# A change to a kernel

A Trainium2 kernel in Tile for eight cores. Each change is traced through the code before it is run; then its result is given, and at the end why.

## The inputs

From the reference program:

~~~python
kernel_name = 'mk_decoder_preln_d1_seqx_r4_4f6002'
~~~

The reference program's inputs, by name, type and shape, before any split over the cores:

~~~text
x: bfloat16 [4, 512, 256]
ctx_1024: bfloat16 [4, 64, 256]
L0_attn_Wq: bfloat16 [256, 256]
L0_attn_bq: bfloat16 [256]
L0_attn_Wk: bfloat16 [256, 256]
L0_attn_bk: bfloat16 [256]
L0_attn_Wv: bfloat16 [256, 256]
L0_attn_bv: bfloat16 [256]
L0_attn_Wo: bfloat16 [256, 256]
L0_attn_bo: bfloat16 [256]
L0_xattn_Wq: bfloat16 [256, 256]
L0_xattn_bq: bfloat16 [256]
L0_xattn_Wk: bfloat16 [256, 256]
L0_xattn_bk: bfloat16 [256]
L0_xattn_Wv: bfloat16 [256, 256]
L0_xattn_bv: bfloat16 [256]
L0_xattn_Wo: bfloat16 [256, 256]
L0_xattn_bo: bfloat16 [256]
L0_ffn_gate_w: bfloat16 [256, 32]
L0_ffn_shared_gate_w: bfloat16 [256, 512]
L0_ffn_shared_up_w: bfloat16 [256, 512]
L0_ffn_shared_down_w: bfloat16 [512, 256]
L0_ffn_routed_gate_w: bfloat16 [32, 256, 512]
L0_ffn_routed_up_w: bfloat16 [32, 256, 512]
L0_ffn_routed_down_w: bfloat16 [32, 512, 256]
~~~

## The kernel

This version passes the check below.

~~~python
import numpy as np
from concourse import bass, mybir
from concourse.kernels.custom_comms.mesh import tile_mesh_allgather_device
bf = mybir.dt.bfloat16
f16 = mybir.dt.float16
f32 = mybir.dt.float32
i32 = mybir.dt.int32
u32 = mybir.dt.uint32
ALU = mybir.AluOpType
ACT = mybir.ActivationFunctionType
AX = mybir.AxisListType
GROUPS = [list(range(8))]
BIG = 20000.0
def input_shard_spec():
    eight = ("core_a", "core_b", "hbm")
    return {
        "x": (("core_a", "core_b"), None, None),
        "ctx_1024": (("core_a", "core_b"), None, None),
        "L0_ffn_routed_gate_w": (eight, None, None),
        "L0_ffn_routed_up_w": (eight, None, None),
        "L0_ffn_routed_down_w": (eight, None, None),
    }
def _tables():
    p = np.arange(128)
    h = np.zeros((128, 348), np.float16)
    e = np.arange(32)
    h[:, 316:348] = 1024 * (e % 4) + 128 * (e // 4)
    h[:, 0:128] = np.eye(128)
    h[:, 128:160] = np.arange(32)
    h[:, 160:168] = np.arange(8)[None, :] * 128 + p[:, None]
    h[112:, 185] = BIG
    h[:, 188:316] = np.arange(1, 129)
    koh = np.zeros((16, 512), np.float16)
    blkind = np.zeros((128, 4, 128), np.float16)
    for kt in range(4):
        row = 8 * (kt // 2) + p // 16
        koh[row, kt * 128 + p] = 1
        blkind[p, kt, row] = 1
    koh[0] = 1
    q = np.arange(256)
    blkq = 8 * (q // 128) + (q % 128) // 16
    pen = (-BIG * (np.arange(16)[:, None] > blkq[None, :])).astype(np.float16)
    g = np.zeros((128, 128 + 512 + 256 + 8), np.float16)
    g[:, 0:128] = p[:, None] < p[None, :]
    g[:, 128:640] = blkind.reshape(128, 512)
    g[:16, 640:896] = pen < 0
    g[:, 896:904] = p[:, None] // 16 == np.arange(8)[None, :]
    core = np.zeros((8, 128, 9), np.float32)
    core[:, :, 0:8] = np.arange(8)[None, :] <= np.arange(8)[:, None, None]
    core[:, :, 8] = 4.0 * np.arange(8)[:, None]
    sel = np.zeros((16, 8, 128), np.float16)
    for i in range(16):
        sel[i, i // 2, 64 * (i % 2):64 * (i % 2) + 64] = 1
    return {"sel": sel, "first": h, "second": g, "koh": koh, "pen": pen, "core": core}
def kernel(tc, ins, outs):
    nc = tc.nc
    V, S, G, PE, SP = nc.vector, nc.scalar, nc.gpsimd, nc.tensor, nc.sync
    out = outs[0]
    T = {k: nc.inline_tensor(v, name="tb_" + k) for k, v in _tables().items()}
    with (
        tc.sbuf_pool(name="cst", bufs=1) as cp,
        tc.sbuf_pool(name="wk", bufs=2) as wk,
        tc.psum_pool(name="ps", bufs=3) as pp,
    ):
        def bank(tag, dt=f32):
            bufs = {"a": 2, "b": 2, "c": 2, "o0": 1, "o1": 1}[tag]
            n = 512 if dt == f32 else 1024
            return pp.tile([128, n], dt, name="bk" + tag, tag=tag, bufs=bufs)
        def load(name, shape, dt, src, eng=None):
            tl = cp.tile(shape, dt, name=name)
            (eng or SP).dma_start(out=tl[:], in_=src)
            return tl
        S.preload_act_table_set("exp_and_others")
        warm = cp.tile([128, 512], f16, name="warm")
        V.memset(warm[:], 0.0)
        wps = bank("b")
        for i in range(9):
            PE.matmul(wps[:], lhsT=warm[:, 0:128], rhs=warm[:], start=True, stop=True)
        X = cp.tile([128, 2, 2, 256], bf, name="X")
        xv = ins["x"][0].rearrange("(t p two) d -> p t two d", t=2, two=2)
        W = {}
        def load_w(a, m, eng):
            W[a, m] = load(f"w_{a}{m}", [128, 2, 256], bf, ins[f"L0_{a}_{m}"].rearrange("(c p) i -> p c i", p=128), eng)
        SP.dma_start(out=X[:, 0], in_=xv[:, 0])
        first = load("first", [128, 348], f16, T["first"][:], S)
        base32 = first[:, 316:348]
        SP.dma_start(out=X[:, 1], in_=xv[:, 1])
        load_w("attn", "Wk", S)
        load_w("attn", "Wq", SP)
        load_w("attn", "Wv", S)
        ident16 = first[:, 0:128]
        iota32 = first[:, 128:160]
        tokid = first[:, 160:168]
        negz = first[:, 184:186]
        iota128 = first[:, 188:316]
        ident32 = cp.tile([128, 128], f32, name="ident32")
        V.tensor_copy(ident32[:], ident16)
        identb = cp.tile([128, 128], bf, name="identb")
        G.tensor_copy(identb[:], ident16)
        bcol = {}
        for a in ("attn", "xattn"):
            for m in ("bk", "bq", "bv"):
                tb = cp.tile([128, 2], bf, name=f"bb_{a}{m}")
                G.dma_start(out=tb[:], in_=ins[f"L0_{a}_{m}"].rearrange("(c p) -> p c", p=128))
                tl = cp.tile([128, 2], f32, name=f"b_{a}{m}")
                G.tensor_scalar_mul(tl[:], tb[:], 0.25 if m == "bq" else 1.0)
                bcol[a, m] = tl
        brow = {}
        for a in ("attn", "xattn"):
            tl = cp.tile([128, 256], bf, name=f"bo_{a}")
            G.dma_start(out=tl[:], in_=ins[f"L0_{a}_bo"][:].partition_broadcast(128))
            brow[a] = tl
        Qp = cp.tile([128, 2, 8, 256], f16, name="Qp")
        Kst = cp.tile([128, 8, 512], f16, name="Kst")
        V.memset(Qp[64:128, 0], 0.0)
        G.memset(Qp[0:64, 1], 0.0)
        for e in range(2):
            SP.dma_start(out=Qp[64 * e:64 * e + 16, e], in_=T["pen"][:].unsqueeze(1).broadcast_to((16, 8, 256)))
            SP.dma_start(out=Kst[64 * e:64 * e + 16], in_=T["koh"][:].unsqueeze(1).broadcast_to((16, 8, 512)))
        sel = cp.tile([128, 8, 128], f16, name="sel")
        G.memset(sel[:], 0.0)
        SP.dma_start(out=sel[0:16], in_=T["sel"][:])
        nmt = cp.tile([128, 2, 128], f16, name="nmt")
        G.memset(nmt[:], 0.0)
        NM = cp.tile([128, 2, 8, 128], f16, name="NM")
        G.memset(NM[:], 0.0)
        negz32 = cp.tile([128, 2], f32, name="negz32")
        G.tensor_copy(negz32[:], negz)
        def stats(src):
            n = len(src)
            st = wk.tile([128, n, 6], f32, name=f"st{n}", bufs=4)
            mv = wk.tile([128, n, 2], f32, name=f"mv{n}", bufs=4)
            for t in range(n):
                V.bn_stats(st[:, t, :], src[t])
                V.bn_aggr(mv[:, t, :], st[:, t, :])
            ve = wk.tile([128, n], f32, name=f"ve{n}", bufs=4)
            V.tensor_scalar(ve[:], mv[:, :, 1], 1e-5, 256.0, ALU.add, ALU.mult)
            y = wk.tile([128, n], f32, name=f"ry{n}", bufs=4)
            V.tensor_scalar(y[:].bitcast(i32), ve[:].bitcast(i32), -0.5, 1597463007.0, ALU.mult, ALU.add)
            a = wk.tile([128, n], f32, name=f"ra{n}", bufs=4)
            for c in (3.0, 12.0):
                if n == 1:
                    V.scalar_tensor_tensor(a[:], y[:], ve[:], y[:], ALU.mult, ALU.mult)
                else:
                    V.tensor_tensor(a[:], y[:], ve[:], ALU.mult)
                    V.tensor_tensor(a[:], a[:], y[:], ALU.mult)
                V.scalar_tensor_tensor(y[:], a[:], -c, y[:], ALU.add, ALU.mult)
                if c == 3.0:
                    yield
            return mv, y
        def layernorm(src, h):
            mv, r = yield from stats(src)
            for t in range(len(src)):
                V.tensor_scalar(h[:, t, :], src[t], mv[:, t, 0:1], r[:, t:t + 1], ALU.subtract, ALU.mult)
            return mv, r
        def weight_t(a, m, scale=1.0):
            wt = cp.tile([128, 2, 256], bf, name=f"wt_{a}{m}")
            ps = bank("b", bf)
            for ic in range(2):
                for oc in range(2):
                    PE.transpose(ps[:, ic * 256 + oc * 128: ic * 256 + oc * 128 + 128], W[a, m][:, oc, ic * 128:(ic + 1) * 128], identb[:])
            S.activation(wt[:].rearrange("p c o -> p (c o)"), ps[:, 0:512], ACT.Copy, scale=scale)
            return wt
        WkT = weight_t("attn", "Wk")
        WqT = weight_t("attn", "Wq", 0.25)
        WvT = weight_t("attn", "Wv")
        hT = [cp.tile([128, 2, 2, 2, 128], f16, name=f"h1T{z}") for z in range(2)]
        for t in range(2):
            h1 = wk.tile([128, 2, 256], f32, name="h1")
            for _ in layernorm([X[:, t, 0], X[:, t, 1]], h1):
                pass
            ps = bank("a")
            for ic in range(2):
                for two in range(2):
                    PE.transpose(ps[:, (2 * ic + two) * 128:(2 * ic + two + 1) * 128], h1[:, two, ic * 128:(ic + 1) * 128], ident32[:])
            p4 = ps[:].rearrange("p (c w q) -> p c (w q)", c=2, w=2)
            S.activation(hT[0][:, :, t].rearrange("p c w q -> p c (w q)"), p4, ACT.Copy)
            V.tensor_tensor(hT[1][:, :, t].rearrange("p c w q -> p c (w q)"), p4, hT[0][:, :, t].rearrange("p c w q -> p c (w q)"), ALU.subtract)
        par = PE.partition_id() % 2
        kd = nc.dram_tensor("kd", [2, 128, 2, 512], f16)
        qd = nc.dram_tensor("qd", [2, 128, 2, 256], f16)
        khl = cp.tile([128, 2, 2, 512], f16, name="khl")
        qhl = cp.tile([128, 2, 2, 256], f16, name="qhl")
        for oc in range(2):
            psk = bank("b")
            for t in range(2):
                n = 0
                for ic in range(2):
                    for hl in range(2):
                        PE.matmul(psk[:, t * 256:(t + 1) * 256], lhsT=WkT[:, ic, oc * 128:(oc + 1) * 128], rhs=hT[hl][:, ic, t].rearrange("p w q -> p (w q)"), start=n == 0, stop=n == 3)
                        n += 1
            S.activation(khl[:, oc, 0], psk[:], ACT.Identity, bias=bcol["attn", "bk"][:, oc:oc + 1])
            V.scalar_tensor_tensor(khl[:, oc, 1], psk[:], bcol["attn", "bk"][:, oc:oc + 1], khl[:, oc, 0], ALU.add, ALU.subtract)
        SP.dma_start(out=kd[:].rearrange("c p r f -> p c r f"), in_=khl[:])
        for oc in range(2):
            psq = bank("a")
            n = 0
            for ic in range(2):
                for hl in range(2):
                    PE.matmul(psq[:, 0:256], lhsT=WqT[:, ic, oc * 128:(oc + 1) * 128], rhs=hT[hl][:, ic, :, bass.ds(par, 1), :].rearrange("p t o q -> p t (o q)"), start=n == 0, stop=n == 3)
                    n += 1
            S.activation(qhl[:, oc, 1], psq[:, 0:256], ACT.Identity, bias=bcol["attn", "bq"][:, oc:oc + 1])
            V.scalar_tensor_tensor(qhl[:, oc, 0], psq[:, 0:256], bcol["attn", "bq"][:, oc:oc + 1], qhl[:, oc, 1], ALU.add, ALU.subtract)
        SP.dma_start(out=qd[:].rearrange("c p r f -> p c r f"), in_=qhl[:])
        for e in range(2):
            SP.dma_start(out=Kst[64 * e + 16:64 * e + 48], in_=kd[e].rearrange("(h d) r f -> (d r) h f", d=16))
            SP.dma_start(out=Kst[64 * e + 48:64 * e + 64], in_=kd[e, :, 0].rearrange("(h d) f -> d h f", d=16))
        for e in range(2):
            SP.dma_start(out=Qp[64 * e + 16:64 * e + 48, e], in_=qd[e].rearrange("(h d) r f -> (d r) h f", d=16))
            SP.dma_start(out=Qp[64 * e + 48:64 * e + 64, e], in_=qd[e, :, 1].rearrange("(h d) f -> d h f", d=16))
        pid = SP.partition_id()
        Xo = cp.tile([128, 2, 1, 256], bf, name="Xo")
        SP.dma_start(out=Xo[:], in_=xv[:, :, bass.ds(pid % 2, 1), :])
        second = load("second", [128, 904], f16, T["second"][:])
        tri16 = second[:, 0:128]
        blkind = second[:, 128:640].rearrange("p (k b) -> p k b", k=4)
        cmask = second[:, 640:896]
        hmask = second[:, 896:904]
        load_w("attn", "Wo", SP)
        load_w("xattn", "Wk", SP)
        load_w("xattn", "Wv", SP)
        ctxs = load("ctxs", [64, 256], bf, ins["ctx_1024"][0])
        load_w("xattn", "Wq", SP)
        load_w("xattn", "Wo", SP)
        gatew = load("gatew", [128, 2, 32], bf, ins["L0_ffn_gate_w"].rearrange("(c p) e -> p c e", p=128))
        core = load("core", [128, 9], f32, T["core"][bass.ds(pid, 1)].rearrange("o p t -> (o p) t"))
        rle = core[:, 0:8]
        c4 = core[:, 8:9]
        sg = load("sg", [128, 2, 512], bf, ins["L0_ffn_shared_gate_w"].rearrange("(c p) e -> p c e", p=128))
        su = load("su", [128, 2, 512], bf, ins["L0_ffn_shared_up_w"].rearrange("(c p) e -> p c e", p=128))
        sd = load("sd", [128, 4, 256], bf, ins["L0_ffn_shared_down_w"].rearrange("(c p) e -> p c e", p=128))
        rg = load("rg", [128, 4, 2, 512], bf, ins["L0_ffn_routed_gate_w"].rearrange("e (c p) i -> p e c i", p=128))
        ru = load("ru", [128, 4, 2, 512], bf, ins["L0_ffn_routed_up_w"].rearrange("e (c p) i -> p e c i", p=128))
        rd = load("rd", [128, 4, 4, 256], bf, ins["L0_ffn_routed_down_w"].rearrange("e (c p) i -> p e c i", p=128))
        Va = cp.tile([128, 4, 16, 17], f16, name="Va")
        G.memset(Va[:, :, :, 16:17], 1.0)
        for t in range(2):
            psv = bank("a")
            for two in range(2):
                n = 0
                for ic in range(2):
                    for hl in range(2):
                        PE.matmul(psv[:, two * 256:(two + 1) * 256], lhsT=hT[hl][:, ic, t, two, :], rhs=WvT[:, ic, :], start=n == 0, stop=n == 3)
                        n += 1
            V.tensor_copy(Va[:, 2 * t:2 * t + 2, :, 0:16], psv[:].rearrange("p (t h d) -> p t h d", t=2, h=16))
        psb = bank("a")
        for kt in range(4):
            PE.matmul(psb[:, 0:272], lhsT=blkind[:, kt, :], rhs=Va[:, kt].rearrange("p h d -> p (h d)"), start=kt == 0, stop=kt == 3)
        Vb = cp.tile([128, 272], f16, name="Vb")
        S.activation(Vb[:], psb[:, 0:272], ACT.Copy)
        SV = cp.tile([128, 2, 272], f32, name="SV")
        for t in range(2):
            pss = bank("a")
            PE.matmul(pss[:, 0:272], lhsT=cmask[:, t * 128:(t + 1) * 128], rhs=Vb[:], start=True, stop=True)
            S.activation(SV[:, t, :], pss[:, 0:272], ACT.Copy)
        def out_const(a, wt):
            bvb = cp.tile([128, 2, 128], bf, name="bvb" + a)
            for ic in range(2):
                G.tensor_scalar(bvb[:, ic, :], ones16[:], bcol[a, "bv"][:, ic:ic + 1], None, ALU.mult)
            ps = bank("c")
            for ic in range(2):
                PE.matmul(ps[:, 0:256], lhsT=bvb[:, ic, :], rhs=wt[:, ic, :], start=ic == 0, stop=ic == 1)
            r = cp.tile([128, 256], f32, name="oc" + a)
            V.tensor_tensor(r[:], ps[:, 0:256], brow[a][:], ALU.add)
            return r
        ones16 = cp.tile([128, 128], f16, name="ones16")
        G.memset(ones16[:], 1.0)
        WoT = weight_t("attn", "Wo")
        XkT = weight_t("xattn", "Wk")
        XvT = weight_t("xattn", "Wv")
        XqT = weight_t("xattn", "Wq", 0.25)
        XoT = weight_t("xattn", "Wo")
        oc1 = out_const("attn", WoT)
        oc2 = out_const("xattn", XoT)
        xb = cp.tile([128, 2, 256], f32, name="xb")
        for t in range(2):
            G.tensor_tensor(xb[:, t], Xo[:, t, 0], oc1[:], ALU.add)
        cT = cp.tile([128, 2, 2, 64], bf, name="cT")
        psc = bank("b", bf)
        for ic in range(2):
            PE.transpose(psc[:, ic * 64:ic * 64 + 64], ctxs[:, ic * 128:(ic + 1) * 128], identb[0:64, 0:64])
        for r in range(2):
            V.tensor_copy(cT[:, :, r, :], psc[:, 0:128].rearrange("p (c k) -> p c k", c=2))
        psk = bank("b")
        for oc in range(2):
            for ic in range(2):
                PE.matmul(psk[:, oc * 64:oc * 64 + 64], lhsT=XkT[:, ic, oc * 128:(oc + 1) * 128], rhs=cT[:, ic, 0, :], start=ic == 0, stop=ic == 1)
        k2s = cp.tile([128, 2, 2, 64], f16, name="k2s")
        K2 = cp.tile([128, 2, 2, 8, 64], f16, name="K2")
        for oc in range(2):
            S.activation(k2s[:, 0, oc], psk[:, oc * 64:oc * 64 + 64], ACT.Identity, bias=bcol["xattn", "bk"][:, oc:oc + 1])
            V.scalar_tensor_tensor(k2s[:, 1, oc], psk[:, oc * 64:oc * 64 + 64], bcol["xattn", "bk"][:, oc:oc + 1], k2s[:, 0, oc], ALU.add, ALU.subtract)
            for hl in range(2):
                G.tensor_tensor(K2[:, hl, oc], k2s[:, hl, oc].unsqueeze(1).broadcast_to((128, 8, 64)), hmask.unsqueeze(2).broadcast_to((128, 8, 64)), ALU.mult)
        V2 = cp.tile([128, 8, 2, 17], f16, name="V2")
        G.memset(V2[:], 0.0)
        G.memset(V2[0:64, :, 0, 16:17], 1.0)
        G.memset(V2[64:128, :, 1, 16:17], 1.0)
        psv = bank("b")
        for ic in range(2):
            PE.matmul(psv[:, 0:256], lhsT=cT[:, ic].rearrange("p r k -> p (r k)"), rhs=XvT[:, ic, :], start=ic == 0, stop=ic == 1)
        pv4 = psv[:, 0:256].rearrange("p (j e d) -> p j e d", j=8, e=2)
        for e in range(2):
            V.tensor_copy(V2[64 * e:64 * e + 64, :, e, 0:16], pv4[64 * e:64 * e + 64, :, e, :])
        x1 = cp.tile([128, 2, 256], f32, name="x1")
        x1b = cp.tile([128, 2, 256], f32, name="x1b")
        x2 = cp.tile([128, 2, 256], f32, name="x2")
        x3 = cp.tile([128, 2, 256], f32, name="x3")
        h3 = cp.tile([128, 2, 256], f32, name="h3")
        h3T = cp.tile([128, 2, 2, 128], f16, name="h3T")
        eix = cp.tile([128, 2, 8], u32, name="eix")
        meta = cp.tile([128, 2, 8], u32, name="meta")
        yall = cp.tile([128, 2, 8, 256], bf, name="yall")
        agx = [nc.dram_tensor(f"agx{t}", [1024, 256], bf) for t in range(2)]
        ret = [nc.dram_tensor(f"ret{t}", [4, 8, 128, 256], bf) for t in range(2)]
        gsum = cp.tile([128, 32], f32, name="gsum")
        psg = bank("c")
        for ic in range(2):
            PE.matmul(psg[:, 0:32], lhsT=ones16[:], rhs=gatew[:, ic, :], start=ic == 0, stop=ic == 1)
        V.tensor_scalar(gsum[:], psg[:, 0:32], -1.0, None, ALU.mult)
        O = [bank("o0"), bank("o1")]
        def max_units():
            late = None
            for t in range(2):
                q = slice(128 * t, 128 * t + 128)
                for g in range(4):
                    mx = wk.tile([128, 2, 2], f32, name="mx", bufs=3)
                    for u in range(2 + 2 * t):
                        if t == 0:
                            j = 2 * g + u
                            s0 = bank("a")
                            for e in range(2):
                                PE.matmul(s0[:, e * 256:(e + 1) * 256], lhsT=Qp[:, e, j, q], rhs=Kst[:, j, 0:256], start=True, stop=True)
                            V.reduce_max(mx[:, u, :], s0[:].rearrange("p (e k) -> p e k", e=2), axis=AX.X)
                        else:
                            j, e = 2 * g + u // 2, u % 2
                            s1 = bank("a")
                            PE.matmul(s1[:], lhsT=Qp[:, e, j, q], rhs=Kst[:, j, :], start=True, stop=True)
                            V.reduce_max(mx[:, u // 2, e:e + 1], s1[:], axis=AX.X)
                        if late:
                            late()
                            late = None
                        yield
                    V.tensor_scalar(NM[:, t, 2 * g:2 * g + 2, 0:128:64], mx[:], -1.0, negz32[:, t:t + 1], ALU.mult, ALU.min)
                    def late(t=t, g=g, q=q):
                        ps = bank("c" if t == 0 else "b", f16)
                        for i in range(2):
                            PE.transpose(ps[:, i * 128:(i + 1) * 128], NM[:, t, 2 * g + i, :], ident16)
                        for e in range(2):
                            S.activation(Qp[64 * e:64 * e + 1, e, 2 * g:2 * g + 2, q], ps[64 * e:64 * e + 1, 0:256].rearrange("p (j q) -> p j q", j=2), ACT.Copy)
            late()
            yield
        def attention_units():
            pv = None
            for t in range(2):
                q = slice(128 * t, 128 * t + 128)
                for j in range(8):
                    for e in ((None,), (0, 1))[t]:
                        b = bank("b")
                        if t == 0:
                            b4 = b[:].rearrange("p (k e q) -> p k e q", k=2, e=2)
                            for n in range(4):
                                PE.matmul(b4[:, n % 2, n // 2], lhsT=Kst[:, j, (n % 2) * 128:(n % 2) * 128 + 128], rhs=Qp[:, n // 2, j, q], start=n == 0, stop=n == 3)
                        else:
                            for kt in range(4):
                                PE.matmul(b[:, kt * 128:(kt + 1) * 128], lhsT=Kst[:, j, kt * 128:(kt + 1) * 128], rhs=Qp[:, e, j, q], start=kt == 0, stop=kt == 3)
                        pT = wk.tile([128, 512], f16, name="pT", bufs=3)
                        S.activation(pT[:], b[:], ACT.Exp)
                        if pv:
                            pv()
                        def pv(t=t, j=j, e=e, pT=pT):
                            for ee in (0, 1) if t == 0 else (e,):
                                h = j + 8 * ee
                                nk = 2 + 2 * t
                                for kt in range(nk):
                                    c = kt * 256 + ee * 128 if t == 0 else kt * 128
                                    PE.matmul(O[t][:, h * 17:h * 17 + 17], lhsT=pT[:, c:c + 128], rhs=Va[:, kt, h, :], start=kt == 0, stop=kt == nk - 1)
                        yield
            pv()
            yield
        ex = [None, None]
        def masked_part(t):
            E = cp.tile([128, 16], f32, name=f"E{t}")
            S.activation(E[:].rearrange("p (e j) -> p j e", j=8), NM[:, t, :, 0:128:64], ACT.Exp)
            ex[t] = cp.tile([128, 16, 17], f32, name=f"ex{t}")
            G.tensor_tensor(ex[t][:], SV[:, t].rearrange("p (h d) -> p h d", h=16), E[:].unsqueeze(2).broadcast_to((128, 16, 17)), ALU.mult)
        def split(t, src, tag, box):
            hi = wk.tile([128, 2, 128], f16, name=f"hi{t}")
            lo = wk.tile([128, 2, 128], f16, name=f"lo{t}")
            ps = bank(tag)
            for ic in range(2):
                PE.transpose(ps[:, ic * 128:(ic + 1) * 128], src[:, ic * 128:(ic + 1) * 128], ident32[:])
            p3 = ps[:, 0:256].rearrange("p (c q) -> p c q", c=2)
            yield
            S.activation(hi[:], p3, ACT.Copy)
            yield
            V.tensor_tensor(lo[:], p3, hi[:], ALU.subtract)
            box[:] = [hi, lo]
        def times(ps, z, wt):
            n = 0
            for x in z:
                for ic in range(2):
                    PE.matmul(ps, lhsT=x[:, ic], rhs=wt[:, ic, :], start=n == 0, stop=n == 3)
                    n += 1
        def chain(t):
            A, Bk = ("c", "c") if t == 0 else ("a", "b")
            z = []
            tot = wk.tile([128, 16, 17], f32, name=f"tot{t}")
            V.tensor_tensor(tot[:], O[t][:, 0:272].rearrange("p (h d) -> p h d", h=16), ex[t][:], ALU.add)
            rc = wk.tile([128, 16], f32, name=f"rc{t}")
            V.reciprocal(rc[:], tot[:, :, 16])
            cx = wk.tile([128, 256], f32, name=f"cx{t}")
            V.tensor_tensor(cx[:].rearrange("p (h d) -> p h d", h=16), tot[:, :, 0:16], rc[:].unsqueeze(2).broadcast_to((128, 16, 16)), ALU.mult)
            yield
            yield from split(t, cx, A, z)
            yield
            ps = bank(Bk)
            times(ps[:, 0:256], z, WoT)
            yield
            V.tensor_tensor(x1[:, t], ps[:, 0:256], xb[:, t], ALU.add)
            h2 = wk.tile([128, 1, 256], f32, name=f"h2{t}")
            yield from layernorm([x1[:, t]], h2)
            yield
            yield from split(t, h2[:, 0], A, z)
            G.tensor_tensor(x1b[:, t], x1[:, t], oc2[:], ALU.add)
            yield
            q2 = wk.tile([128, 2, 2, 128], f16, name=f"q2{t}")
            psq = bank(Bk)
            for oc in range(2):
                n = 0
                for x in z:
                    for ic in range(2):
                        PE.matmul(psq[:, oc * 128:(oc + 1) * 128], lhsT=XqT[:, ic, oc * 128:(oc + 1) * 128], rhs=x[:, ic], start=n == 0, stop=n == 3)
                        n += 1
            yield
            bq = bcol["xattn", "bq"]
            for oc in range(2):
                S.activation(q2[:, 0, oc], psq[:, oc * 128:(oc + 1) * 128], ACT.Identity, bias=bq[:, oc:oc + 1])
            yield
            mx = wk.tile([128, 16], f32, name=f"mx2{t}")
            ss = []
            for oc in range(2):
                ss.append(bank(A))
                PE.matmul(ss[oc][:], lhsT=q2[:, 0, oc], rhs=K2[:, 0, oc].rearrange("p h k -> p (h k)"), start=True, stop=True)
                V.scalar_tensor_tensor(q2[:, 1, oc], psq[:, oc * 128:(oc + 1) * 128], bq[:, oc:oc + 1], q2[:, 0, oc], ALU.add, ALU.subtract)
            yield
            V.reduce_max(mx[:, 0:8], ss[0][:].rearrange("p (h k) -> p h k", h=8), axis=AX.X)
            yield
            V.reduce_max(mx[:, 8:16], ss[1][:].rearrange("p (h k) -> p h k", h=8), axis=AX.X)
            def scores(oc, b):
                for j in range(4):
                    n = j
                    for a, c in ((0, 0), (0, 1), (1, 0)):
                        PE.matmul(b[:, j * 128:(j + 1) * 128], lhsT=K2[:, a, oc, 2 * j:2 * j + 2, :].rearrange("p h k -> p (h k)"), rhs=q2[:, c, oc], start=n == 0, stop=False)
                        n += 1
            def shift(oc, b):
                for j in range(4):
                    PE.matmul(b[:, j * 128:(j + 1) * 128], lhsT=sel[:, oc * 4 + j, :], rhs=nmt[:, t], start=False, stop=j == 3)
                p2 = wk.tile([128, 512], f16, name=f"p2{t}")
                S.activation(p2[:], b[:], ACT.Exp)
                return p2
            def pv2(oc, p2):
                for j in range(4):
                    jj = oc * 4 + j
                    PE.matmul(O2[:, jj * 34:jj * 34 + 34], lhsT=p2[:, j * 128:(j + 1) * 128], rhs=V2[:, jj].rearrange("p e d -> p (e d)"), start=True, stop=True)
            b0 = bank(Bk)
            scores(0, b0)
            nm2 = wk.tile([128, 16], f16, name=f"nm2{t}")
            V.tensor_scalar(nm2[:], mx[:], -1.0, None, ALU.mult)
            yield
            pn = bank(A, f16)
            PE.transpose(pn[0:16, 0:128], nm2[:], ident16)
            V.tensor_copy(nmt[0:16, t, :], pn[0:16, 0:128])
            yield
            O2 = bank(f"o{t}")
            b1 = bank(A)
            scores(1, b1)
            p20 = shift(0, b0)
            yield
            p21 = shift(1, b1)
            yield
            pv2(0, p20)
            yield
            pv2(1, p21)
            yield
            tot2 = O2[:, 0:272].rearrange("p (h d) -> p h d", h=16)
            V.reciprocal(rc[:], tot2[:, :, 16])
            V.tensor_tensor(cx[:].rearrange("p (h d) -> p h d", h=16), tot2[:, :, 0:16], rc[:].unsqueeze(2).broadcast_to((128, 16, 16)), ALU.mult)
            yield
            yield from split(t, cx, A, z)
            yield
            ps = bank(Bk)
            times(ps[:, 0:256], z, XoT)
            yield
            V.tensor_tensor(x2[:, t], ps[:, 0:256], x1b[:, t], ALU.add)
            yield
            yield from split(t, x2[:, t], A, z)
            yield
            psl = bank(Bk)
            times(psl[:, 0:32], z, gatew)
            mv, r = yield from stats([x2[:, t]])
            lc = wk.tile([128, 32], f32, name=f"lc{t}")
            V.scalar_tensor_tensor(lc[:], gsum[:], mv[:, 0, 0:1], psl[:, 0:32], ALU.mult, ALU.add)
            top = wk.tile([128, 8], f32, name=f"top{t}")
            V.max(top[:], lc[:])
            V.max_index(eix[:, t], top[:], lc[:])
            tile_mesh_allgather_device(tc, meta[:, t], eix[:, t, 0:1], "R p t -> S p (R t)", replica_groups=GROUPS, stream=f"m{t}")
            yield
            sc = wk.tile([128, 1], f32, name=f"sc{t}")
            V.tensor_scalar(sc[:], top[:, 0:1], r[:], 0.5, ALU.mult, ALU.mult)
            S.activation(sc[:], sc[:], ACT.Tanh)
            V.tensor_scalar(h3[:, t], x2[:, t], mv[:, 0, 0:1], r[:], ALU.subtract, ALU.mult)
            V.tensor_scalar(sc[:], sc[:], 0.5, 0.5, ALU.mult, ALU.add)
            xs = cp.tile([128, 256], bf, name=f"xs{t}")
            V.tensor_scalar(xs[:], h3[:, t], sc[:], None, ALU.mult)
            tile_mesh_allgather_device(tc, agx[t][:].rearrange("(r p) d -> p r d", p=128), xs[:], "R p d -> S p R d", replica_groups=GROUPS, stream=f"x{t}")
            yield
        def swiglu(t, xT, wg, wu, wd, box):
            pg, pu = bank("b"), bank("c")
            for ps, w in ((pg, wg), (pu, wu)):
                for I in range(4):
                    for ic in range(2):
                        PE.matmul(ps[:, I * 128:(I + 1) * 128], lhsT=w[:, ic, I * 128:(I + 1) * 128], rhs=xT[:, ic], start=ic == 0, stop=ic == 1)
                if ps is pg:
                    th = wk.tile([128, 512], f32, name="th", bufs=3)
                    S.activation(th[:], pg[:], ACT.Tanh, scale=0.5)
                    yield
            V.scalar_tensor_tensor(th[:], th[:], 1.0, pg[:], ALU.add, ALU.mult)
            yield
            act = wk.tile([128, 512], bf, name="act", bufs=3)
            V.tensor_tensor(act[:], th[:], pu[:], ALU.mult)
            yield
            ps = bank("o1")
            for I in range(4):
                PE.matmul(ps[:, 0:256], lhsT=act[:, I * 128:(I + 1) * 128], rhs=wd[:, I, :], start=I == 0, stop=I == 3)
            box[:] = [ps]
            yield
        def shared(t):
            ps = bank("o0")
            for ic in range(2):
                PE.transpose(ps[:, ic * 128:(ic + 1) * 128], h3[:, t, ic * 128:(ic + 1) * 128], ident32[:])
            S.activation(h3T[:, t], ps[:, 0:256].rearrange("p (c q) -> p c q", c=2), ACT.Copy)
            yield
            box = []
            yield from swiglu(t, h3T[:, t], sg, su, sd, box)
            V.scalar_tensor_tensor(x3[:, t], box[0][:, 0:256], 0.5, x2[:, t], ALU.mult, ALU.add)
            yield
        lst = [cp.tile([128, 4], i32, name=f"lst{t}") for t in range(2)]
        ri = [cp.tile([128, 1], i32, name=f"ri{t}") for t in range(2)]
        def lists(t):
            eloc = wk.tile([128, 8], f32, name="eloc")
            V.tensor_scalar(eloc[:], meta[:, t], c4, None, ALU.subtract)
            oh = wk.tile([128, 4, 8], f16, name="oh")
            V.tensor_tensor(oh[:], eloc[:].unsqueeze(1).broadcast_to((128, 4, 8)), iota32[:, 0:4].unsqueeze(2).broadcast_to((128, 4, 8)), ALU.is_equal)
            yield
            cnt = wk.tile([128, 4], f16, name="cnt")
            with nc.allow_low_precision("counts up to 8"):
                V.reduce_sum(cnt[:], oh[:], axis=AX.X)
            pb = bank("o0")
            PE.matmul(pb[:, 0:4], lhsT=tri16, rhs=cnt[:], start=True, stop=True)
            inc = wk.tile([128, 4, 8], f32, name="inc")
            for e in range(4):
                V.tensor_tensor_scan(inc[:, e], ones16[:, 0:8], oh[:, e], 0.0, ALU.mult, ALU.add)
            A = wk.tile([128, 8, 4], f16, name="A")
            V.tensor_tensor(A[:], oh[:].rearrange("p e c -> p c e"), tokid.unsqueeze(2).broadcast_to((128, 8, 4)), ALU.mult)
            yield
            V.tensor_tensor(inc[:], inc[:], pb[:, 0:4].unsqueeze(2).broadcast_to((128, 4, 8)), ALU.add)
            V.tensor_tensor(inc[:], inc[:], oh[:], ALU.mult)
            pos = wk.tile([128, 8], f32, name="pos")
            V.reduce_sum(pos[:], inc[:].rearrange("p e c -> p c e"), axis=AX.X)
            yield
            B = wk.tile([128, 8, 128], f16, name="B")
            pl = bank("o0")
            for c in range(8):
                V.tensor_scalar(B[:, c, :], iota128, pos[:, c:c + 1], None, ALU.is_equal)
                PE.matmul(pl[:, 0:4], lhsT=B[:, c, :], rhs=A[:, c, :], start=c == 0, stop=c == 7)
                if c % 2 == 1:
                    yield
            V.tensor_copy(lst[t][:], pl[:, 0:4])
            yield
        def gathers(t):
            xg = []
            for e in range(4):
                g = wk.tile([128, 256], bf, name="xg", bufs=8)
                G.indirect_dma_start(out=g[:], out_offset=None, in_=agx[t][:], in_offset=bass.IndirectOffsetOnAxis(ap=lst[t][:, e:e + 1].bitcast(u32), axis=0))
                xg.append(g)
            return xg
        def expert(t, e, xg):
            px = bank("o0", bf)
            for ic in range(2):
                PE.transpose(px[:, ic * 128:(ic + 1) * 128], xg[:, ic * 128:(ic + 1) * 128], identb[:])
            xT = wk.tile([128, 2, 128], bf, name="xT", bufs=3)
            S.activation(xT[:].rearrange("p c q -> p (c q)"), px[:, 0:256], ACT.Copy)
            yield
            box = []
            yield from swiglu(t, xT, rg[:, e], ru[:, e], rd[:, e], box)
            ye = wk.tile([128, 256], bf, name="ye", bufs=4)
            S.activation(ye[:], box[0][:, 0:256], ACT.Copy, scale=0.5)
            tile_mesh_allgather_device(tc, ret[t][e].rearrange("r p d -> p r d"), ye[:], "R p d -> S p R d", replica_groups=GROUPS, stream=f"r{t}{e}")
            yield
        def pipeline(gens, lag):
            gens, live, n = list(gens), [], 0
            while gens or live:
                if gens and n % lag == 0:
                    live.append(gens.pop(0))
                n += 1
                live = [g for g in live if next(g, g) is not g]
                yield
        def rows(t):
            own = wk.tile([128, 1], f32, name="own")
            V.tensor_copy(own[:], eix[:, t, 0:1])
            m = wk.tile([128, 8], f32, name="mb")
            V.tensor_copy(m[:], meta[:, t])
            oh = wk.tile([128, 32, 8], f16, name="oh32")
            V.tensor_tensor(oh[:], m[:].unsqueeze(1).broadcast_to((128, 32, 8)), iota32.unsqueeze(2).broadcast_to((128, 32, 8)), ALU.is_equal)
            yield
            cnt = wk.tile([128, 32], f16, name="cnt32")
            with nc.allow_low_precision("counts up to 8"):
                V.reduce_sum(cnt[:], oh[:], axis=AX.X)
            pb = bank("o0")
            PE.matmul(pb[:, 0:32], lhsT=tri16, rhs=cnt[:], start=True, stop=True)
            yield
            sel32 = wk.tile([128, 40], f32, name="sel32")
            pbb = wk.tile([128, 32], f32, name="pbb")
            V.tensor_tensor(pbb[:], pb[:, 0:32], base32, ALU.add)
            V.scalar_tensor_tensor(sel32[:, 0:32], iota32, own[:], pbb[:], ALU.is_equal, ALU.mult)
            V.scalar_tensor_tensor(sel32[:, 32:40], m[:], own[:], rle, ALU.is_equal, ALU.mult)
            pos = wk.tile([128, 1], f32, name="pos1")
            V.reduce_sum(pos[:], sel32[:], axis=AX.X)
            V.tensor_scalar(ri[t][:], pos[:], -1.0, None, ALU.add)
            yield
        def collect(t):
            yg = wk.tile([128, 256], bf, name="yg")
            G.indirect_dma_start(out=yg[:], out_offset=None, in_=ret[t][:].rearrange("e r p d -> (e r p) d"), in_offset=bass.IndirectOffsetOnAxis(ap=ri[t][:].bitcast(u32), axis=0))
            yo = wk.tile([128, 256], bf, name="yo")
            V.tensor_tensor(yo[:], yg[:], x3[:, t], ALU.add)
            tile_mesh_allgather_device(tc, yall[:, t], yo[:], "R p d -> S p R d", replica_groups=GROUPS, stream=f"y{t}")
            for hf in range(2):
                ov = out[2 * hf:2 * hf + 2].rearrange("b (t p two) d -> t p b two d", t=2, two=2)[t]
                (SP, S)[hf].dma_start(out=ov, in_=yall[:, t, 4 * hf:4 * hf + 4].rearrange("p (b two) d -> p b two d", two=2))
        def run(gen, n=10 ** 6):
            for _ in range(n):
                if next(gen, gen) is gen:
                    return False
            return True
        EN = mybir.EngineType
        mu, au, ch0, ch1 = max_units(), attention_units(), chain(0), chain(1)
        run(mu, 5)
        for i in range(8):
            run(au, 1)
            run(mu, 1)
            if i == 4:
                masked_part(0)
        run(au, 1)
        run(ch0)
        run(mu, 1)
        for i in range(15):
            run(au, 1)
            run(mu, 1)
        masked_part(1)
        run(mu)
        run(au)
        run(ch1, 7)
        with tc.manual_schedule(engines={EN.PE, EN.DVE, EN.Activation, EN.Pool}):
            def batch0():
                yield from lists(0)
                xg0 = gathers(0)
                yield from shared(0)
                yield from rows(0)
                yield from pipeline([expert(0, e, xg0[e]) for e in range(4)], 3)
            b0 = batch0()
            run(ch1, 2)
            while run(ch1, 1):
                run(b0, 1)
            run(b0, 6)
            run(lists(1))
            xg1 = gathers(1)
            run(b0, 4)
            run(shared(1))
            run(b0)
            run(rows(1))
            tail = pipeline([expert(1, e, xg1[e]) for e in range(4)], 3)
            run(tail, 5)
            collect(0)
            run(tail)
            collect(1)
~~~

## The check

Each version is built for the chip and then run in the instruction-level simulator with its race detector on. The run must end, and the outputs must be finite and agree with the reference within bounds. A version can fail by a data race, a semaphore race, a deadlock, NaN or inf, wrong values, a read of memory that it has not written, or a refusal by the build. The simulator fills memory that was never written with NaN and refuses most reads of bytes that still belong to an earlier tile. Tile gives a tile its slot at its first write; tiles of one tag take their slots in the order in which the code first writes them, while other ready work may be reordered; a deadlock over slots is found when the kernel is built.

## Change 1, to the kernel above

~~~diff
--- before.py
+++ after.py
@@ -133,6 +133,7 @@
             for t in range(n):
                 V.bn_stats(st[:, t, :], src[t])
                 V.bn_aggr(mv[:, t, :], st[:, t, :])
+            yield mv
             ve = wk.tile([128, n], f32, name=f"ve{n}", bufs=4)
             V.tensor_scalar(ve[:], mv[:, :, 1], 1e-5, 256.0, ALU.add, ALU.mult)
             y = wk.tile([128, n], f32, name=f"ry{n}", bufs=4)
@@ -145,8 +146,6 @@
                     V.tensor_tensor(a[:], y[:], ve[:], ALU.mult)
                     V.tensor_tensor(a[:], a[:], y[:], ALU.mult)
                 V.scalar_tensor_tensor(y[:], a[:], -c, y[:], ALU.add, ALU.mult)
-                if c == 3.0:
-                    yield
             return mv, y
         def layernorm(src, h):
             mv, r = yield from stats(src)
@@ -493,12 +492,13 @@
             times(ps[:, 0:256], z, XoT)
             yield
             V.tensor_tensor(x2[:, t], ps[:, 0:256], x1b[:, t], ALU.add)
-            yield
+            yield ROUTER
             yield from split(t, x2[:, t], A, z)
+            st = stats([x2[:, t]])
+            mv = next(st)
             yield
             psl = bank(Bk)
             times(psl[:, 0:32], z, gatew)
-            mv, r = yield from stats([x2[:, t]])
             lc = wk.tile([128, 32], f32, name=f"lc{t}")
             V.scalar_tensor_tensor(lc[:], gsum[:], mv[:, 0, 0:1], psl[:, 0:32], ALU.mult, ALU.add)
             top = wk.tile([128, 8], f32, name=f"top{t}")
@@ -506,6 +506,11 @@
             V.max_index(eix[:, t], top[:], lc[:])
             tile_mesh_allgather_device(tc, meta[:, t], eix[:, t, 0:1], "R p t -> S p (R t)", replica_groups=GROUPS, stream=f"m{t}")
             yield
+            try:
+                while True:
+                    next(st)
+            except StopIteration as end:
+                r = end.value[1]
             sc = wk.tile([128, 1], f32, name=f"sc{t}")
             V.tensor_scalar(sc[:], top[:, 0:1], r[:], 0.5, ALU.mult, ALU.mult)
             S.activation(sc[:], sc[:], ACT.Tanh)
@@ -643,6 +648,10 @@
                 if next(gen, gen) is gen:
                     return False
             return True
+        def weave(a, b):
+            while run(a, 1):
+                run(b, 1)
+        ROUTER = "router"
         EN = mybir.EngineType
         mu, au, ch0, ch1 = max_units(), attention_units(), chain(0), chain(1)
         run(mu, 5)
@@ -666,21 +675,21 @@
                 yield from lists(0)
                 xg0 = gathers(0)
                 yield from shared(0)
-                yield from rows(0)
                 yield from pipeline([expert(0, e, xg0[e]) for e in range(4)], 3)
             b0 = batch0()
             run(ch1, 2)
-            while run(ch1, 1):
+            while next(ch1) is not ROUTER:
                 run(b0, 1)
-            run(b0, 6)
-            run(lists(1))
+            run(ch1)
+            run(b0, 3)
+            run(rows(0))
+            weave(lists(1), b0)
             xg1 = gathers(1)
-            run(b0, 4)
+            run(b0)
             run(shared(1))
-            run(b0)
             run(rows(1))
             tail = pipeline([expert(1, e, xg1[e]) for e in range(4)], 3)
-            run(tail, 5)
+            run(tail, 8)
             collect(0)
             run(tail)
             collect(1)
~~~

### Trace

1. The diff in order.
 - `stats`: adds `yield mv` after the bn_aggr loop and drops the yield at `c == 3.0`. It touches wk tags `st`, `mv`, `ve`, `ry`, `ra`.
 - `chain`: `yield ROUTER` after x2. `st = stats([x2[:, t]])` is advanced once before `psl`, and finished after the `m{t}` allgather.
 - `weave(a, b)`: one step of a, then one of b, until a ends. `ROUTER` is a string.
 - `batch0`: `yield from rows(0)` leaves it.
 - Driver: the ch1 loop stops at ROUTER, then `run(ch1)`, `run(b0, 3)`, `run(rows(0))`, `weave(lists(1), b0)`, gathers, `run(b0)`, `run(shared(1))`, and `run(tail, 8)` instead of 5. It touches the PSUM tags o0 (1 buf), o1 (1 buf), a, b and c (2 bufs each).

2. Stats. `yield mv` hands the tile out after `V.bn_aggr` is emitted. `layernorm` still gets `return mv, y` through `yield from`, and the early callers discard yielded values. In `chain`, `mv = next(st)` gives the tile that `lc` reads through `mv[:, 0, 0:1]`, already written. The `while True: next(st)` then raises StopIteration with value `(mv, y)`, so `r = end.value[1]` is y. All of `ve`, `y`, `a` are emitted before `sc` reads r. Names hold; closed.

3. Name `ROUTER`. `ROUTER = "router"` comes after the definition of chain, but before `ch0, ch1 = chain(0), chain(1)` are advanced. It is a closure variable bound in time. `run(ch0)` goes through it without comparing. Closed.

4. Count of ch1. Yields for t = 1: 1 after cx; 2, 3 in split; 4; 5 after times; 6 inside layernorm (still one); 7; 8, 9 in split; 10; 11 q2 matmuls; 12; 13; 14; 15; 16; 17; 18; 19; 20; 21; 22, 23 in split; 24; 25 after times with XoT; 26 ROUTER. `run(ch1, 7)` takes 1 to 7, `run(ch1, 2)` takes 8 and 9. The loop runs b0 once for each of yields 10 to 25, so b0 has had 16 steps at ROUTER.

5. Count of b0. `lists` yields after oh, after A, after pos, four times in the c loop (c = 1, 3, 5, 7), and after `lst`: 8. `shared` yields once, then swiglu four times (th, scalar_tensor_tensor, act, box), then once after x3: 6. So steps 1 to 14 are lists and shared, and step 15 is pipeline tick 0. Steps 15 and 16 are ticks 0 and 1.

6. Does ch1 collide with b0 before that? O2 holds o1 from segment 19 to its last read in segment 21. Shared's o1 write is b0 step 13, after yield 22. For tag b, XoT's `ps` (segment 25) and expert 0's `pg` (step 16) use both slots. `x2` reads `ps` in segment 26, then `psl` takes the freed slot while `pg` waits for step 17. `split` uses tag a. No cycle; closed.

7. `run(b0, 3)` takes steps 17, 18, 19, that is ticks 2, 3, 4. In `pipeline`, `n % lag == 0` with lag 3 starts expert i at tick 3i, and its first segment does `px = bank("o0", bf)`, two transposes and the read into xT. So o0 is written by experts at ticks 0, 3, 6, 9. Ticks 0 and 3 are past; 6 and 9 are still to come. `run(rows(0))` writes and reads its `pb` in o0 with nothing interleaved; that closes.

8. The weave by hand. Trip w runs segment w of `lists(1)`, then tick 4 + w of the experts.
 - w = 1: eloc, oh; tick 5.
 - w = 2: `pb = bank("o0")`, matmul into it; tick 6, which contains expert 2's px.
 - w = 3: `V.tensor_tensor(inc[:], inc[:], pb[:, 0:4]...` reads pb; tick 7.
 - w = 4: `pl = bank("o0")`, matmuls c = 0, 1 with `start=c == 0`; tick 8.
 - w = 5: matmuls c = 2, 3; tick 9, which contains expert 3's px.
 - w = 6, 7: matmuls c = 4 to 7, `stop=c == 7`; ticks 10, 11.
 - w = 8: `V.tensor_copy(lst[t][:], pl[:, 0:4])`; tick 12.

9. Does w = 2 lock? Expert 2's transposes need pb's slot, which is freed by the DVE read in segment 3. Tick 6 steps expert 0 (ends), expert 1 (act, whose pu was computed earlier), then expert 2, so no DVE work placed before the pb read needs a PE instruction after px. DVE reaches the read, pb is released, PE goes on. Only a stall.

10. Does w = 5 lock? Expert 3's `PE.transpose(px...)` is a first write of a new tile in tag o0, where `bufs` is 1. The slot belongs to pl until `V.tensor_copy(lst[t][:], pl[:, 0:4])`. That copy depends on the matmuls c = 4 to 7 into pl. Those are emitted in trips 6 and 7, behind the transpose, on the same engine. The block is `tc.manual_schedule(engines={EN.PE, EN.DVE, EN.Activation, EN.Pool})`, so by its name and engine set PE keeps the written order. The transpose waits for the release, the release waits for the copy, the copy waits for matmuls queued behind the transpose: a closed cycle. The Trainium skill's TensorE page states that matmuls start and complete in program order, with only weight loads pulled ahead, so the hardware queue does not break it either.

11. Is the finding sensitive to a miscount? pl is open over trips 4 to 7, four expert ticks in a row, and an expert starts every third tick while any remain. Tick 9 would have to come before trip 4, or after trip 7, to be harmless. With 4 ticks of offset it is trip 5; an error of one either way gives trip 4 or 6. All of these lie inside the window.

12. The old order is consistent with this: there the ch1 loop gave b0 23 steps (ticks 0 to 5 after rows), `run(b0, 6)` covered ticks 6 to 11, all px writes included, and `run(lists(1))` then had o0 to itself. The replaced driver lines were what kept o0 free.

13. Remaining places. `run(b0)` finishes the experts before `shared(1)` and `rows(1)`. `run(tail, 8)` places `collect(0)` later, and its `ri[0]` was written by rows(0) before. `x3` of t = 0 is written at b0 step 14. Nothing found there.

14. Weighing. The certain fault under the written PE order is the one-slot cycle on tag o0 between pl's unfinished accumulation and expert 3's px. No data is exchanged wrongly first, because slot allocation holds the transpose back rather than overwriting pl. The forecast is a deadlock over slots, found when the kernel is built. The remaining doubt is whether the scheduler may move the later pl matmuls ahead of the transpose.

Verdict before the run: it deadlocks (chance of passing: 5 in 100).

### Result

The version deadlocked.

~~~text
concourse.bass_interp.DeadlockException: Deadlock detected!
Tile bko0_1497 (needed by I-1498, InstMatmult from kernel.py::596) is waiting for a slot of tag 'o0' of pool 'ps' (bufs=1); all of that tag's slots are held by bko0_1468.
If the tiles on a line above must be live at the same time, raise bufs= for their tag or give some of them another tag.
Core 0, ins I-1499, InstMatmult from kernel.py::596 deadlocked waiting for instruction I-1498, InstMatmult from kernel.py::596 to start in instruction I-1499
Core 0, ins I-1501, InstActivation from kernel.py::598 deadlocked waiting for instruction I-1498, InstMatmult from kernel.py::596 to complete in instruction I-1501
Core 0, ins I-1501, InstActivation from kernel.py::598 deadlocked waiting for instruction I-1499, InstMatmult from kernel.py::596 to complete in instruction I-1501
Core 0, ins I-1503, InstMatmult from kernel.py::581 deadlocked waiting for instruction I-1499, InstMatmult from kernel.py::596 to start in instruction I-1503
Core 0, ins I-1505, InstMatmult from kernel.py::581 deadlocked waiting for instruction I-1503, InstMatmult from kernel.py::581 to start in instruction I-1505
Core 0, ins I-1507, InstMatmult from kernel.py::540 deadlocked waiting for instruction I-1505, InstMatmult from kernel.py::581 to start in instruction I-1507
Core 0, ins I-1508, InstMatmult from kernel.py::540 deadlocked waiting for instruction I-1507, InstMatmult from kernel.py::540 to start in instruction I-1508
Core 0, ins I-1509, InstMatmult from kernel.py::540 deadlocked waiting for instruction I-1508, InstMatmult from kernel.py::540 to start in instruction I-1509
Core 0, ins I-1513, InstMatmult from kernel.py::528 deadlocked waiting for instruction I-1501, InstActivation from /
~~~

## Trying a fix

Step 10 found it: bko0_1468 is `pl`, bko0_1497 is expert 3's `px`, written by I-1498; I-1503 and I-1505 are later `pl` matmuls queued behind it. The repair can give `pl` of t = 1 a slot no woven expert needs; tag `a` is idle once ch1 ends.

~~~diff
--- before.py
+++ after.py
@@ -576,5 +576,5 @@
             yield
             B = wk.tile([128, 8, 128], f16, name="B")
-            pl = bank("o0")
+            pl = bank("o0" if t == 0 else "a")
             for c in range(8):
                 V.tensor_scalar(B[:, c, :], iota128, pos[:, c:c + 1], None, ALU.is_equal)
~~~

Only `px` and the short-lived `pb` then use tag o0 in the weave, so expert 3's transposes wait for no unfinished group. The list for t = 0 keeps o0, because chain 1 still uses both slots of `a` beside it. The PSUM total stays at eight banks, and `swiglu` uses only b, c and o1. The remaining risk is a second fault after trip 5, in the later gathers or `run(tail, 8)`; the slot counts there show none. Chance of passing: 90 in 100.

The patched version passed the check.

The pass confirms that moving `pl` of t = 1 cures the deadlock, with no second fault behind it for the check; the patched version was not run on a chip. `pb` stayed in o0 and passed, so step 9's stall does not lock. The patch adds no order and gives up no part of the change. It does occupy a slot of tag `a`, which is free after chain 1 has ended.

## Why change 1 failed

The rule, from the message and the check's own text, is that a tile's first write waits for a slot of its tag, and in this block PE keeps the written order. So no first write of a one-slot tag may stand between an open tile there and a matmul that its last read needs.

Before the change `run(b0, 6)` had already emitted every px of batch 0, and `run(lists(1))` then ran without interruption.

On a chip. The build stops while the instructions are being ordered, so no program exists and nothing reaches a chip.

The trace in hindsight. The forecast of the trace was right, and step 10 decided it. The counts that lead to it hold: 16 `b0` steps at ROUTER, tick 4 after `run(b0, 3)`, tick 9 in trip 5.

Step 11 is false in "Tick 9 would have to come before trip 4, or after trip 7, to be harmless". In trip 7 the tick already follows the matmuls for c = 6, 7, so the copy would depend on nothing behind px. The locking trips are 4 to 6, and trip 5 lies inside.

The result settles the doubt in step 14 whether the scheduler moves the pl matmuls forward: I-1503 waits for I-1499 to start. Step 10 had inferred that order from the name `manual_schedule`. The patched version also bears out step 9: `pb` of `lists(1)` is still in o0 when tick 6 starts expert 2, and the run passes.

To carry over. When two generators are interleaved under `tc.manual_schedule`, list for each one-slot PSUM tag the steps from a tile's first write to its last read, and check that the other generator first-writes no tile of that tag between that first write and the last matmul that read needs. A tag with more slots locks in the same way once all of them are held by tiles whose last read needs a matmul written after the new first write.
